# A change to a kernel

A Trainium2 kernel in raw Bass. Each change is traced through the code before it is run; then its result is given, and at the end why.

## The inputs

From the reference program:

~~~python
kernel_name = 'mk_xattn_seq_d4_seqx_r8_bd66a8'
~~~

The reference program's inputs, by name, type and shape:

~~~text
x: float32 [2, 256, 256]
ctx_2048: float32 [2, 512, 256]
mask_BxS2_ik0: int32 [2, 512]
mask_BxS2_bf1: bool [2, 512]
L0_xattn_q_w: float32 [256, 256]
L0_xattn_q_b: float32 [256]
L0_xattn_kv_w: float32 [256, 512]
L0_xattn_kv_b: float32 [512]
L0_xattn_out_w: float32 [256, 256]
L0_xattn_out_b: float32 [256]
L0_xattn_postnorm_w: float32 [256]
L0_xattn_mlp_w1: float32 [256, 1024]
L0_xattn_mlp_b1: float32 [1024]
L0_xattn_mlp_w2: float32 [1024, 256]
L0_xattn_mlp_b2: float32 [256]
L1_xattn_ln1_scale: float32 [256]
L1_xattn_ln1_offset: float32 [256]
L1_xattn_wq1: float32 [256, 2048]
L1_xattn_bq1: float32 [2048]
L1_xattn_wk1: float32 [256, 2048]
L1_xattn_bk1: float32 [2048]
L1_xattn_wv1: float32 [256, 2048]
L1_xattn_bv1: float32 [2048]
L1_xattn_wo1: float32 [2048, 256]
L1_xattn_bo1: float32 [256]
L1_xattn_bias_k1: float32 [1, 1, 16, 128]
L1_xattn_bias_v1: float32 [1, 1, 16, 128]
L1_xattn_ln2_scale: float32 [256]
L1_xattn_ln2_offset: float32 [256]
L1_xattn_wq2: float32 [256, 2048]
L1_xattn_bq2: float32 [2048]
L1_xattn_wk2: float32 [256, 2048]
L1_xattn_bk2: float32 [2048]
L1_xattn_wv2: float32 [256, 2048]
L1_xattn_bv2: float32 [2048]
L1_xattn_wo2: float32 [2048, 256]
L1_xattn_bo2: float32 [256]
L1_xattn_bias_k2: float32 [1, 1, 16, 128]
L1_xattn_bias_v2: float32 [1, 1, 16, 128]
L1_xattn_ln_mlp_scale: float32 [256]
L1_xattn_ln_mlp_offset: float32 [256]
L1_xattn_w_fc1: float32 [256, 1024]
L1_xattn_b_fc1: float32 [1024]
L1_xattn_w_fc2: float32 [1024, 256]
L1_xattn_b_fc2: float32 [256]
L2_xattn_Wq: float32 [256, 256]
L2_xattn_Wk: float32 [256, 256]
L2_xattn_Wv: float32 [256, 256]
L2_xattn_Wo: float32 [256, 256]
L2_xattn_ln_gamma: float32 [256]
L2_xattn_ln_beta: float32 [256]
L2_xattn_gate: float32 [1]
L3_xattn_ln1_w: float32 [256]
L3_xattn_ln1_b: float32 [256]
L3_xattn_q_w: float32 [256, 256]
L3_xattn_q_b: float32 [256]
L3_xattn_k_w: float32 [256, 256]
L3_xattn_k_b: float32 [256]
L3_xattn_v_w: float32 [256, 256]
L3_xattn_v_b: float32 [256]
L3_xattn_cproj_w: float32 [256, 256]
L3_xattn_cproj_b: float32 [256]
L3_xattn_ln2_w: float32 [256]
L3_xattn_ln2_b: float32 [256]
L3_xattn_fc_w: float32 [256, 1024]
L3_xattn_fc_b: float32 [1024]
L3_xattn_proj_w: float32 [1024, 256]
L3_xattn_proj_b: float32 [256]
~~~

## The kernel

This version passes the check below. Parts that the changes do not touch are left out, as marked.

~~~python
from contextlib import ExitStack
import numpy as np
import concourse.bass as bass
from concourse import mybir
F32 = mybir.dt.float32
F32R = mybir.dt.float32r
I32 = mybir.dt.int32
U8 = mybir.dt.uint8
ALU = mybir.AluOpType
ACT = mybir.ActivationFunctionType
AX = mybir.AxisListType
P = 128
B = 2
Q = 256
S = 512
D = 256
KT = D // P
ROWS = B * Q
RT = ROWS // P
CT = B * S // P
H = 16
DN = D // H
DW = 128
# ... lines 24 to 28 left out
def raw(ap):
    return ap.bitcast(F32)
class Ring:
# ... lines 32 to 34 left out
        self.full = sem(f"{name}_full")
        self.hi_done = sem(f"{name}_hi_done")
        self.free = [sem(f"{name}_free{i}") for i in range(self.n)]
        self.regular = regular
    def bank(self, job):
        return self.banks[job % self.n]
    def wait_bank(self, pe, job, late=0):
        if self.regular or job >= self.n:
            pe.wait_ge(self.free[job % self.n], job // self.n + late)
    def wait_evacuated(self, engine, job, late=0):
        engine.wait_ge(self.free[job % self.n], job // self.n + 1 + late)
    def freed_by(self, job):
        return self.free[job % self.n]
def product3(nc, out, lhs, rhs, start, stop, loose=False):
    (lh, ll), (rh, rl) = lhs, rhs
    nc.tensor.matmul(out, lh, rh, start=start, stop=False, skip_group_check=loose)
    nc.tensor.matmul(out, lh, rl, start=False, stop=False, skip_group_check=loose)
    return nc.tensor.matmul(out, ll, rh, start=False, stop=stop, skip_group_check=loose)
def both(pair, index):
    return tuple(t[index] for t in pair)
class Chain:
    def __init__(self, engine, done):
        self.engine, self.done, self.count = engine, done, 0
    def __call__(self, instruction):
        self.count += 1
        instruction.then_inc(self.done, 1)
        self.engine.wait_ge(self.done, self.count)
def row_statistics(nc, link, rows, tiles, stats, moments, shifted, eps, centred):
    for t in range(tiles):
        last = nc.vector.bn_stats(stats[:, t, :], rows[:, t, :])
# ... lines 65 to 67 left out
        last = nc.vector.bn_aggr(moments[:, t, :], stats[:, t, :])
# ... lines 69 to 75 left out
class Phase:
# ... lines 77 to 86 left out
    def sb(self, name, shape, dt=F32):
        return self.ctx.enter_context(self.nc.sbuf_tensor(f"{self.name}_{name}", shape, dt))
    def hilo(self, name, shape):
        return self.sb(name + "_hi", shape, F32R), self.sb(name + "_lo", shape, F32R)
    def psum(self, n):
        return [self.ctx.enter_context(self.nc.psum_tensor(f"{self.name}_bank{i}", [P, 512], F32)) for i in range(n)]
    def sem(self, name):
        self.sems.append(self.nc.alloc_semaphore(f"{self.name}_{name}"))
        return self.sems[-1]
    def ring(self, banks, regular=False):
        return Ring(banks, self.sem, "ring", regular)
    def block(self):
        return self.ctx.enter_context(self.nc.Block())
def transpose_context(nc, io, keep):
    with Phase(nc, "prep") as ph:
        ctx_rows = ph.sb("ctx_rows", [P, CT, D])
        ring = ph.ring(ph.psum(4))
        loaded, cleared, ident_ready = ph.sem("loaded"), ph.sem("cleared"), ph.sem("ident_ready")
        block = ph.block()
        jobs = [(keep["ctxT"], ctx_rows, kt, 4 * g) for kt in range(KT) for g in range(CT // 4)]
        jobs += [(keep["latT"], keep["x"], kt, 0) for kt in range(KT)]
        @block.sync
        def _(sp):
            sp.dma_start(ctx_rows[:, :, :], io["ctx_2048"].rearrange("b (t p) d -> p (b t) d", p=P)).then_inc(loaded, 16)
            sp.dma_start(keep["x"][:, :, :], io["x"].rearrange("b (t p) d -> p (b t) d", p=P)).then_inc(loaded, 16)
        @block.gpsimd
        def _(pool):
            nc.gpsimd.memset(keep["ident"][:, :], 0.0).then_inc(cleared, 1)
            pool.wait_ge(cleared, 1)
            nc.gpsimd.affine_select(out=keep["ident"][:, :], in_=keep["ident"][:, :], compare_op=ALU.not_equal, fill=1.0,
                                    base=0, pattern=[[-1, P]], channel_multiplier=1).then_inc(ident_ready, 1)
        @block.tensor
        def _(pe):
            pe.wait_ge(loaded, 32)
            pe.wait_ge(ident_ready, 1)
            for job, (_, rows, kt, t0) in enumerate(jobs):
                ring.wait_bank(pe, job)
                for t in range(4):
                    last = nc.tensor.transpose(ring.bank(job)[:, t * P:(t + 1) * P],
                                               rows[:, t0 + t, kt * P:(kt + 1) * P], keep["ident"][:, :])
                last.then_inc(ring.full, 1)
        @block.scalar
        def _(act):
            for job, (to, _, kt, t0) in enumerate(jobs):
                act.wait_ge(ring.full, job + 1)
                nc.scalar.copy(to[0][:, kt, t0 * P:t0 * P + 512], ring.bank(job)[:, :]).then_inc(ring.hi_done, 1)
        @block.vector
        def _(dve):
            for job, (to, _, kt, t0) in enumerate(jobs):
                dve.wait_ge(ring.hi_done, job + 1)
                nc.vector.tensor_tensor(to[1][:, kt, t0 * P:t0 * P + 512], ring.bank(job)[:, :],
                                        raw(to[0][:, kt, t0 * P:t0 * P + 512]), ALU.subtract).then_inc(ring.freed_by(job), 1)
def narrow_attention(nc, io, keep, cfg):
    name, nk, queries, sources = cfg["name"], cfg["nk"], cfg["queries"], cfg["keys"]
    nkt = nk // P
    extra = nk - S
    quads = H // 4
    units = B * quads
    OCTETS = B * KT
    with Phase(nc, name) as ph:
        w_qkv = ph.sb("w_qkv", [P, 2, 3, 512], F32R)
        w_out = ph.sb("w_out", [P, 2, 2, 512], F32R)
        bias = ph.sb("bias", [P, 8])
        out_bias = ph.sb("out_bias", [P, D])
        gate = ph.sb("gate", [P, 1])
        mask_row = ph.sb("mask_row", [1, B, nk], F32R)
        q_parts = ph.sb("q_parts", [P, 2, KT, ROWS], F32R)
        qT = [q_parts[:, part, :, :] for part in range(2)]
        kT = ph.hilo("kT", [P, KT, B * nk])
# ... lines 156 to 162 left out
        TSLOTS = 5
        probsT = ph.sb("probsT", [P, TSLOTS, 2 * nkt * P])
        flat = probsT[:, :, :].rearrange("p s n -> p (s n)")
        stage = flat[:, 0:5 * 512].rearrange("p (i n) -> p i n", i=5)
        if cfg["bias_values"]:
# ... lines 168 to 170 left out
            spread = ph.sb("spread", [P, 2, H, H])
            wide_loaded, spread_clear, spread_ready = ph.sem("wide_loaded"), ph.sem("spread_clear"), ph.sem("spread_ready")
        mask_raw = flat[0:1, 5 * 512:5 * 512 + B * S].bitcast(cfg["mask_dtype"])[:, 0:B * S]
        neg_max, row_sum, inverse = (ph.sb(n, [P, small_slots]) for n in ("neg_max", "row_sum", "inverse"))
        attended = [ph.sb("attended_hi", [P, quads, ROWS], F32R), q_parts[:, :, :, :].rearrange("p s k n -> p (s k) n")]
        slot_width = -(-nk // 512) * 512
        score_banks = score_slots * slot_width // 512
        banks = ph.psum(8 - score_banks)
        scores = ph.ctx.enter_context(nc.psum_tensor(f"{name}_scores", [P, score_slots, slot_width], F32))
        ring = ph.ring(banks)
# ... lines 181 to 202 stand in the diff
        HEADS = units * 4
        def key_source(part, kt, b, c0, n):
            src, per = (sources[0], S) if c0 < S else (sources[1], extra)
            at = b * per + (c0 if c0 < S else c0 - S)
            return src[part][:, kt, at:at + n]
# ... lines 208 to 211 left out
        for t in range(HEADS):
            if product_before(t) is not None:
# ... lines 214 to 216 left out
        def slot_scores(m):
            return scores[:, m % score_slots, 0:nk]
        job_of = {what: u0 + i for i, what in enumerate(order)}
        o0 = u0 + len(order)
        by_act = lambda g, c: (c + (g if tj % 2 else 0)) % 2 == 0
# ... lines 222 to 230 stand in the diff
                    sp.dma_start(out_bias[:, :], io[cfg["out_bias"]].partition_broadcast(P)).then_inc(small_loaded, 16)
            if cfg["bias_values"]:
# ... lines 233 to 253 stand in the diff
                for a in range(2):
                    for c, (kp, qp) in enumerate(((0, 0), (0, 1), (1, 0))):
                        row = 64 * a + 16 * c
                        for to, of, at, n in ((k_stack[r][row:row + 16, :, :], k_dram[kp], b * nk, nk),
                                              (q_stack[r][row:row + 16, a:8:2, :], q_dram[qp], b * Q, Q)):
                            heads = of[kt * P:(kt + 1) * P, at:at + n].rearrange("(t a r) n -> a r t n", a=2, r=DN)[a]
                            sp.dma_start(raw(to), heads).then_inc(stack_loaded[r], 16)
                    row = 64 * a + 48
                    sp.dma_start(raw(k_stack[r][row:row + 1, :, :]),
                                 mask_dram[0:1, b:b + 1, :].broadcast_to([1, 4, nk])).then_inc(stack_loaded[r], 16)
        stack_dmas = 14
# ... lines 265 to 275 stand in the diff
                    nc.gpsimd.memset(raw(q_stack[r][64 * a + 32:64 * a + 64, a:8:2, :]), 1.0).then_inc(cleared[r], 1)
                pool.wait_ge(cleared[r], 2)
                if r:
                    pool.wait_ge(ring.full, u0)
                nc.gpsimd.memset(raw(k_stack[r][:, :, :]), 0.0).then_inc(cleared[r], 1)
            for m in range(2 * HEADS):
                slot, small = m % probs_slots, m % small_slots
                if m % 2 == 0:
                    pool.wait_ge(exp_done, m + 2)
                    nc.gpsimd.tensor_tensor(inverse[:, small:small + 2], row_sum[:, small:small + 2],
                                            minus_one[:, 0:2], ALU.pow).then_inc(inverse_done, 1)
                    pool.wait_ge(inverse_done, m // 2 + 1)
                nc.gpsimd.tensor_scalar(probs[:, slot, :], probs[:, slot, :], inverse[:, small:small + 1], 1.0,
# ... lines 289 to 308 stand in the diff
                pe.wait_ge(w_lo, 3)
                ring.wait_bank(pe, job)
                for t in range(2):
                    for kt in range(KT):
                        last = product3(nc, ring.bank(job)[:, t * D:(t + 1) * D],
                                        [key_source(part, kt, b, (t0 + t) * P, P) for part in range(2)],
                                        [t_[:, kt, :] for t_ in wv], kt == 0, kt == KT - 1)
                last.then_inc(ring.full, 1)
            if cfg["bias_values"]:
# ... lines 318 to 323 left out
                last.then_inc(ring.full, 1)
            def transpose_head(g):
                pe.wait_ge(normed, 2 * g + 2)
                for c in range(tj):
# ... lines 328 to 333 left out
                    last.then_inc(ring.full, 1)
            def product_v(unit):
# ... lines 336 to 338 left out
                for back in range(ring.n):
                    ring.wait_evacuated(pe, unit_copies(unit)[-1 - back])
                for kt in range(nkt):
                    for j in range(4):
                        g = 4 * unit + j
                        moving = probsT[:, g % TSLOTS, :].rearrange("p (t k n) -> p t k n", t=2, k=nkt)[:, :, kt, :]
                        last = nc.tensor.matmul(ring.bank(job)[32 * j:32 * j + 32, 0:Q],
                                                v[:, b * nkt + kt, 32 * (4 * quad + j):32 * (4 * quad + j) + 32],
                                                moving, start=kt == 0, stop=kt == nkt - 1)
                last.then_inc(ring.full, 1)
            for g in range(HEADS + LAG):
# ... lines 350 to 363 left out
                if t >= 0:
                    if product_before(t) is not None:
# ... lines 366 to 369 left out
            pe.wait_ge(w_lo, 5)
            for t in range(RT):
                job = o0 + t
                ring.wait_bank(pe, job)
                for quad in range(quads):
# ... lines 375 to 400 stand in the diff
                for t in range(2):
                    last = nc.scalar.copy(v[:, b * nkt + t0 + t, :].rearrange("p (h d) -> p h d", h=H)[:, :, 0:DN],
                                          ring.bank(job)[:, t * D:(t + 1) * D].rearrange("p (h d) -> p h d", h=H))
                last.then_inc(ring.freed_by(job), 1)
            if cfg["bias_values"]:
                act.wait_ge(ring.full, m0 + 1)
                nc.scalar.copy(keep["bias_values"][:, :, :].rearrange("h i n -> h (i n)"),
                               ring.bank(m0)[0:H, 0:2 * D]).then_inc(ring.freed_by(m0), 1)
            def evacuate(t):
                if product_before(t) is not None:
                    high_v(product_before(t))
                for c in range(tj):
                    if by_act(t, c):
                        job = job_of["T", t, c]
                        act.wait_ge(ring.full, job + 1)
                        nc.scalar.copy(probsT[:, t % TSLOTS, c * 512:(c + 1) * 512],
                                       ring.bank(job)[:, :]).then_inc(ring.freed_by(job), 1)
            def high_v(unit):
                job = job_of["V", unit, 0]
                b, quad = divmod(unit, quads)
                act.wait_ge(ring.full, job + 1)
                nc.scalar.activation(attended[0][:, quad, b * Q:(b + 1) * Q], ring.bank(job)[:, 0:Q], ACT.Identity,
                                     bias=bias[:, 4 + quad:5 + quad]).then_inc(ring.hi_done, 1)
            for g in range(HEADS + LAG):
                if g < HEADS:
                    for m in (2 * g, 2 * g + 1):
                        small = m % small_slots
                        act.wait_ge(max_done, m + 1)
                        if m >= probs_slots:
                            act.wait_ge(ring.full, job_of["T", (m - probs_slots) // 2, tj - 1] + 1)
                        nc.scalar.activation(probs[:, m % probs_slots, :], slot_scores(m), ACT.Exp,
                                             bias=neg_max[:, small:small + 1],
                                             accum_out=row_sum[:, small:small + 1]).then_inc(exp_done, 1)
                if g >= LAG:
                    evacuate(g - LAG)
            high_v(units - 1)
# ... lines 437 to 447 stand in the diff
            nc.vector.tensor_scalar(mask_row[0:1, :, 0:S], mask_raw[0:1, :].rearrange("o (b s) -> o b s", b=B), 0.0, MASKED,
                                    ALU.is_equal, ALU.mult).then_inc(mask_ready, 1)
            dve.wait_ge(bias_ready, 1)
            def low(job, nth, out, col, n):
# ... lines 452 to 461 stand in the diff
                for i in range(2):
                    last = nc.vector.tensor_tensor(spread[:, i, :, :].rearrange("p a b -> p (a b)")[:, 0:H * H:H + 1],
                                                   wide_cols[:, i, 3, :], wide_cols[:, i, 2, :], ALU.subtract)
                last.then_inc(spread_ready, 1)
# ... lines 466 to 473 stand in the diff
                    for m in (2 * g, 2 * g + 1):
                        small = m % small_slots
                        dve.wait_ge(scores_full, m + 1)
                        nc.vector.tensor_reduce(neg_max[:, small:small + 1], slot_scores(m), AX.X, ALU.max,
                                                negate=True).then_inc(max_done, 1)
                if t >= 0:
                    if product_before(t) is not None:
                        low_v(product_before(t))
                    for c in range(tj):
                        if not by_act(t, c):
                            job = job_of["T", t, c]
                            dve.wait_ge(ring.full, job + 1)
                            nc.vector.tensor_copy(probsT[:, t % TSLOTS, c * 512:(c + 1) * 512],
                                                  ring.bank(job)[:, :]).then_inc(ring.freed_by(job), 1)
# ... lines 488 to 494 left out
            for t in range(RT):
                job = o0 + t
                rows = (keep["x"] if cfg["in_place"] else keep["sum"])[:, t, :]
                dve.wait_ge(ring.full, job + 1)
                nc.vector.scalar_tensor_tensor(rows, ring.bank(job)[:, 0:D], gate[:, 0:1] if cfg["gated"] else 1.0, rows,
                                               ALU.mult, ALU.add).then_inc(ring.freed_by(job), 1)
def normalised_rows(nc, io, keep, name, lnp, out, eps, context=False):
    with Phase(nc, name) as ph:
        parts = NormParts(ph, lnp, CT if context else RT)
        rows = ph.sb("ctx_rows", [P, CT, D]) if context else keep["x"]
        rows_loaded = ph.sem("rows_loaded")
        ring = ph.ring(ph.psum(4))
        block = ph.block()
        @block.sync
        def _(sp):
            parts.load(sp, io)
            if context:
                sp.dma_start(rows[:, :, :], io["ctx_2048"].rearrange("b (t p) d -> p (b t) d", p=P)).then_inc(rows_loaded, 16)
        @block.gpsimd
        def _(pool):
            parts.root(nc, pool)
        @block.tensor
        def _(pe):
            parts.transpose(nc, pe, ring, keep)
        @block.scalar
        def _(act):
            parts.scale(nc, act, ring)
        @block.vector
        def _(dve):
            link = Chain(dve, parts.dve_done)
            if context:
                dve.wait_ge(rows_loaded, 16)
            parts.normalise(nc, dve, link, rows, eps, True)
            parts.split(nc, dve, link, ring, out)
# ... lines 529 to 534 stand in the diff
        self.shifted, self.power, self.rstd = ph.sb("shifted", [P, tiles]), ph.sb("power", [P, tiles]), ph.sb("rstd", [P, tiles])
        self.scale_shift = ph.sb("scale_shift", [P, 4])
# ... lines 537 to 571 stand in the diff
    def split(self, nc, dve, link, ring, out):
        for job, (kt, t0) in enumerate(self.jobs, self.first):
            hi, lo, whole = (t[:, kt, t0 * P:t0 * P + 512] for t in (*out, self.whole))
            dve.wait_ge(ring.hi_done, job + 1)
            link(nc.vector.tensor_copy(hi, whole))
            nc.vector.tensor_tensor(lo, whole, raw(hi), ALU.subtract).then_inc(ring.freed_by(job), 1)
def mlp(nc, io, keep, cfg):
    with Phase(nc, cfg["name"]) as ph:
        parts = NormParts(ph, cfg["lnp"])
        stage = ph.sb("stage", [P, 8, 512])
# ... lines 582 to 584 left out
        hT = ph.hilo("hT", [P, KT, ROWS])
# ... lines 586 to 588 left out
        ring = ph.ring(ph.psum(4))
        loaded = [ph.sem(f"loaded{i}") for i in range(4)]
        small_loaded, w_hi, w_lo = ph.sem("small_loaded"), ph.sem("w_hi"), ph.sem("w_lo")
        stored = keep["stored"]
        block = ph.block()
        w1 = [t[:, 0:4, :].rearrange("p (k s) n -> p k (s n)", k=KT) for t in w]
        w2 = [t[:, 4:8, :].rearrange("p s (g n) -> p (s g) n", g=2) for t in w]
        rows = keep[cfg["rows"]]
# ... lines 597 to 599 left out
        def _(sp):
            parts.load(sp, io)
            for i in range(4):
                sp.dma_start(stage[:, 2 * i:2 * i + 2, :], io[cfg["w"]][:, 2 * i:2 * i + 2, :]).then_inc(loaded[i], 16)
            sp.dma_start(b1[:, :], io[cfg["b1"]]).then_inc(small_loaded, 16)
            sp.dma_start(b2[:, :], io[cfg["b2"]].partition_broadcast(P)).then_inc(small_loaded, 16)
            if fold:
                fold.load(sp, io)
            if cfg["out"] is not None:
                for t in range(RT):
                    ring.wait_evacuated(sp, down0 + t)
                    sp.dma_start(io["out"].rearrange("b (t p) d -> p (b t) d", p=P)[:, t, :], keep["x"][:, t, :]).then_inc(stored, 16)
                sp.wait_ge(stored, 16 * RT)
        @block.gpsimd
        def _(pool):
            parts.root(nc, pool)
            if fold:
                fold.multiply(nc, pool)
        @block.tensor
        def _(pe):
            parts.transpose(nc, pe, ring, keep)
            for m in range(FT):
                job = up0 + m
                if m == 0:
                    ring.wait_evacuated(pe, 0)
                    ring.wait_evacuated(pe, 1)
                pe.wait_ge(w_lo, 4)
                ring.wait_bank(pe, job)
                for kt in range(KT):
                    last = product3(nc, ring.bank(job)[:, :], [t[:, kt, m * P:(m + 1) * P] for t in w1],
                                    [t[:, kt, :] for t in hT], kt == 0, kt == KT - 1)
                last.then_inc(ring.full, 1)
            pe.wait_ge(w_lo, 8)
            for t in range(RT):
                job = down0 + t
                ring.wait_bank(pe, job)
                for f in range(FT):
                    if t == 0:
                        ring.wait_evacuated(pe, up0 + f)
                    last = product3(nc, ring.bank(job)[:, 0:D], [x[:, f, t * P:(t + 1) * P] for x in hidden],
                                    [x[:, f, :] for x in w2], f == 0, f == FT - 1)
                last.then_inc(ring.full, 1)
        @block.scalar
        def _(act):
            for i in range(8):
                act.wait_ge(loaded[i // 2], 16)
                nc.scalar.copy(w[0][:, i, :], stage[:, i, :]).then_inc(w_hi, 1)
            parts.scale(nc, act, ring)
            act.wait_ge(small_loaded, 32)
            for m in range(FT):
                job = up0 + m
                act.wait_ge(ring.full, job + 1)
                if m >= 2:
                    ring.wait_evacuated(act, job - 2)
                nc.scalar.activation(activated[:, m % 2, :], ring.bank(job)[:, :], cfg["gelu"],
                                     bias=b1[:, m:m + 1]).then_inc(ring.hi_done, 1)
        @block.vector
        def _(dve):
            link = Chain(dve, parts.dve_done)
# ... lines 659 to 681 left out
class BiasKeyFold:
    def __init__(self, ph):
        self.wq = [ph.sb(f"fold_wq{i}", [P, KT, H * DW]) for i in range(2)]
        self.bias_k = [ph.sb(f"fold_bias_k{i}", [P, H * DW]) for i in range(2)]
        self.loaded = [ph.sem(f"fold_loaded{i}") for i in range(2)]
        self.multiplied = ph.sem("fold_multiplied")
    def load(self, sp, io):
        for i in range(2):
            sp.dma_start(self.bias_k[i][:, :], io[f"L1_bias_k{i + 1}"].partition_broadcast(P)).then_inc(self.loaded[i], 16)
            sp.dma_start(self.wq[i][:, :, :], io[f"L1_wq{i + 1}"].rearrange("(k p) n -> p k n", p=P)).then_inc(self.loaded[i], 16)
# ... lines 692 to 703 left out
def wide_attention(nc, io, keep, cfg):
# ... lines 705 to 707 left out
    scale = float(DW) ** -0.5
    PROJ = [("q", 0), ("q", 1), ("k", 0, 0), ("k", 0, 1), ("k", 1, 0), ("k", 1, 1)] + [("v", t) for t in range(0, CT, 2)]
    SHARES = [PROJ[0:3], PROJ[3:6], PROJ[6:8], PROJ[8:10]]
    FIRST = PROJ[2:]
    with Phase(nc, name) as ph:
        stage = [ph.sb(f"stage{j}", [P, 2048]) for j in range(2)]
# ... lines 714 to 720 left out
        out_bias = ph.sb("out_bias", [P, D])
# ... lines 722 to 728 left out
        parts = NormParts(ph, f"L1_ln{i}p", first=len(FIRST))
# ... lines 730 to 733 left out
        ring = ph.ring(banks)
        loaded, small_loaded = [ph.sem(f"loaded{j}") for j in range(2)], ph.sem("small_loaded")
        pool_done, w_ready, wo_ready = ph.sem("pool_done"), ph.sem("w_ready"), ph.sem("wo_ready")
        cols_scaled, out_done, scores_full = ph.sem("cols_scaled"), ph.sem("out_done"), ph.sem("scores_full")
        max_done, exp_done, normed, dve_done = ph.sem("max_done"), ph.sem("exp_done"), ph.sem("normed"), ph.sem("dve_done")
# ... lines 739 to 741 left out
        block = ph.block()
# ... lines 743 to 745 left out
        for item in FIRST + ["norm0", "norm1", "bias_scores"] + PROJ[0:2]:
# ... lines 747 to 767 left out
        def _(sp):
            for c in FIRST_ORDER:
                sp.dma_start(stage[0][:, c * 512:(c + 1) * 512],
                             io[f"L1_w{i}"][0][:, c * 512:(c + 1) * 512]).then_inc(first_loaded[c], 16)
                if c == 1:
                    parts.load(sp, io)
                    sp.dma_start(cols[:, :, :], io[f"L1_cols{i}"]).then_inc(small_loaded, 16)
                    sp.dma_start(bk[:, :], io[f"L1_bk{i}"]).then_inc(small_loaded, 16)
                    sp.dma_start(out_bias[:, :], io[f"L1_bo{i}"].partition_broadcast(P)).then_inc(small_loaded, 16)
            for p in range(1, PAIRS):
                if p == 2:
                    sp.wait_ge(first_lo, 3)
                if p >= 2:
                    sp.wait_ge(wo_ready, p - 1)
                sp.dma_start(stage[p % 2][:, :], io[f"L1_w{i}"][p]).then_inc(loaded[p % 2], 16)
        @block.gpsimd
        def _(pool):
            link = Chain(pool, pool_done)
            nc.gpsimd.memset(ones[:, :], 1.0).then_inc(ones_set, 1)
            parts.root(nc, pool)
            for p in range(PAIRS):
# ... lines 789 to 801 left out
                part = stage[j][:, 1536:2048]
# ... lines 803 to 806 left out
        def _(pe):
            def project(p, item):
                j, job = p % 2, job_of[p, item]
                wq, wk, wv = ([t[:, c * 512:(c + 1) * 512].rearrange("p (k n) -> p k n", k=KT) for t in w[j]] for c in range(3))
# ... lines 811 to 826 left out
            def score(g):
# ... lines 828 to 830 left out
                for qt in range(2):
                    at = b * Q + qt * P
# ... lines 833 to 908 left out
                last = nc.tensor.transpose(ring.bank(job)[0:H, t * P:(t + 1) * P], bias_probs[:, t, :], keep["ident"][:, :])
# ... lines 910 to 912 left out
                last = nc.tensor.matmul(sums[:, t, :], bias_probsT[:, t * P:(t + 1) * P], keep["bias_values"][:, i - 1, :],
                                        start=False, stop=True, skip_group_check=True)
# ... lines 915 to 927 left out
        def _(act):
# ... lines 929 to 971 left out
        def _(dve):
            link = Chain(dve, dve_done)
            highs = [0]
            def low(job, out, column, n=512):
                highs[0] += 1
                dve.wait_ge(ring.hi_done, highs[0])
                source = ring.bank(job)[:, 0:n]
                if column is None:
                    nc.vector.tensor_tensor(out[1], source, raw(out[0]), ALU.subtract).then_inc(ring.freed_by(job), 1)
                else:
                    nc.vector.scalar_tensor_tensor(out[1], source, column, raw(out[0]), ALU.add,
                                                   ALU.subtract).then_inc(ring.freed_by(job), 1)
            def low_weights(n, c):
                dve.wait_ge(first_hi, n)
                part = np.s_[:, c * 512:(c + 1) * 512]
                nc.vector.scalar_tensor_tensor(w[0][1][part], stage[0][part], 1.0 if c else scale, raw(w[0][0][part]),
                                               ALU.mult, ALU.subtract).then_inc(first_lo, 1)
            norm_link = Chain(dve, parts.dve_done)
# ... lines 990 to 994 left out
            nc.vector.tensor_scalar(cols[:, 0, :], cols[:, 0, :], scale, None, ALU.mult).then_inc(cols_scaled, 1)
            dve.wait_ge(cols_scaled, 1)
            dve.wait_ge(ones_set, 1)
            dve.wait_ge(parts.normed_ready, 1)
# ... lines 999 to 1007 left out
            dve.wait_ge(ring.hi_done, highs[0])
# ... lines 1009 to 1013 left out
            for g in range(LAST + 2):
# ... lines 1015 to 1027 left out
                if g <= LAST:
# ... lines 1029 to 1032 left out
                    for qt in range(2):
                        nc.vector.tensor_scalar(probs[:, s, qt, :], probs[:, s, qt, :], inverse[:, qt:qt + 1], None,
                                                ALU.mult).then_inc(normed, 1)
# ... lines 1036 to 1044 left out
def program(nc, io):
    with ExitStack() as ctx:
        def sb(name, shape, dt=F32):
            return ctx.enter_context(nc.sbuf_tensor(name, shape, dt))
        keep = {"x": sb("x_rows", [P, RT, D]), "sum": sb("sum_rows", [P, RT, D]), "ident": sb("ident", [P, P]),
                "bias_scores": sb("bias_scores", [P, RT, H]), "neg_bias_scores": sb("neg_bias_scores", [P, RT, H]),
                "bias_values": sb("bias_values", [H, 2, D]), "folded": sb("folded", [P, 2, KT, H])}
        for name, n in (("ctxT", B * S), ("latT", ROWS)):
            keep[name] = sb(name + "_hi", [P, KT, n], F32R), sb(name + "_lo", [P, KT, n], F32R)
        keep["stored"] = ctx.enter_context(nc.semaphore("stored"))
        keep["hT"] = keep["latT"]
# ... lines 1056 to 1062 stand in the diff
            cfg = dict(name=f"L1a{i}", index=i)
# ... lines 1064 to 1103 stand in the diff
    a = {name: np.asarray(value) for name, value in inputs.items()}
    def tiles(w):
        return w.reshape(-1, P, w.shape[1]).transpose(1, 0, 2)
    def columns(vector):
        return vector.reshape(-1, P).T
    def padded_heads(w):
        out = np.zeros((H, 32, w.shape[1]), w.dtype)
        out[:, 0:DN] = w.reshape(H, DN, -1)
        return out.reshape(H * 32, -1)
    def narrow(q, k, v, o):
        return np.concatenate([tiles(w).reshape(P, -1, 512) for w in (q, k, v, padded_heads(o))], axis=1)
# ... lines 1115 to 1142 left out
    for n in (1, 2):
        wq, wk, wv, wo = (a[f"L1_xattn_w{m}{n}"] for m in "qkvo")
# ... lines 1145 to 1151 left out
    arrays, io = {}, {}
    for name, value in t.items():
        arrays[f"in_{name}"] = np.ascontiguousarray(value)
        io[name] = nc.dram_tensor(f"in_{name}", value.shape, mybir.dt.from_np(value.dtype), kind="ExternalInput").ap()
    io["out"] = nc.dram_tensor("out_x", (B, Q, D), F32, kind="ExternalOutput").ap()
# ... lines 1157 to 1159 left out
~~~

## The check

Each version is built for the chip and then run in the instruction-level simulator with its race detector on. The run must end, and the outputs must be finite and agree with the reference within bounds. A version can fail by a data race, a semaphore race, a deadlock, NaN or inf, wrong values, a read of memory that it has not written, or a refusal by the build. The simulator fills memory that was never written with NaN and refuses most reads of bytes that still belong to an earlier tile.

## Change 1, to the kernel above

~~~diff
--- before.py
+++ after.py
@@ -181,22 +181,25 @@
         q_dram = nc.dram_tensor(f"{name}_q_dram", [2, D, ROWS], F32).ap()
         k_dram = nc.dram_tensor(f"{name}_k_dram", [2, D, B * nk], F32).ap()
         mask_dram = nc.dram_tensor(f"{name}_mask_dram", [1, B, nk], F32).ap()
-        written = [ph.sem(f"written{i}") for i in range(KT)]
+        written = [ph.sem(f"written{o}") for o in range(OCTETS)]
         loaded, small_loaded = [ph.sem(f"loaded{i}") for i in range(5)], ph.sem("small_loaded")
-        q_scaled, w_hi, w_lo = ph.sem("q_scaled"), ph.sem("w_hi"), ph.sem("w_lo")
+        w_hi, w_lo = ph.sem("w_hi"), ph.sem("w_lo")
         zeroed, padded, cleared, mask_ready, gate_ready, resid_ready = ph.sem("zeroed"), ph.sem("padded"), [ph.sem(f"cleared{i}") for i in range(2)], ph.sem("mask_ready"), ph.sem("gate_ready"), ph.sem("resid_ready")
         stack_loaded = [ph.sem(f"stack_loaded{i}") for i in range(2)]
         scores_full, max_done, exp_done = ph.sem("scores_full"), ph.sem("max_done"), ph.sem("exp_done")
         inverse_done, normed, dve_done, bias_ready = ph.sem("inverse_done"), ph.sem("normed"), ph.sem("dve_done"), ph.sem("bias_ready")
         block = ph.block()
+        WEIGHTS = (1, 0, 2, 3, 4)
         w = [[w_qkv[:, part, i, :] if i < 3 else w_out[:, part, i - 3, :] for i in range(5)] for part in range(2)]
         wq, wk, wv = ([w[part][i].rearrange("p (k n) -> p k n", k=KT) for part in range(2)] for i in range(3))
         wo = [w_out[:, part, :, :].rearrange("p s (g n) -> p (s g) n", g=2) for part in range(2)]
-        q_jobs = [(mt,) for mt in range(KT)]
-        k_jobs = [(mt, b, c0, n) for mt in range(KT) for b in range(B) for c0, n in ([(0, S)] + ([(S, extra)] if extra else []))]
+        key_jobs = {(mt, b): [("k", mt, b, c0, n) for c0, n in ([(0, S)] + ([(S, extra)] if extra else []))]
+                    for mt in range(KT) for b in range(B)}
+        front = key_jobs[0, 0] + key_jobs[1, 0] + (key_jobs[0, 1] if cfg["rows"] else [])
+        parts = NormParts(ph, cfg["lnp"], first=len(front)) if cfg["rows"] else None
+        front += (["rows"] * KT if parts else []) + [("q", 0), ("q", 1)] + ([] if parts else key_jobs[0, 1]) + key_jobs[1, 1]
         v_jobs = [(b, 2 * i) for b in range(B) for i in range(nkt // 2)]
-        k0 = len(q_jobs)
-        v0 = k0 + len(k_jobs)
+        v0 = len(front)
         m0 = v0 + len(v_jobs)
         u0 = m0 + (1 if cfg["bias_values"] else 0)
         tj = 2 * nkt // 4
@@ -222,9 +225,11 @@
         unit_copies = lambda unit: [job_of["T", 4 * unit + j, c] for j in range(4) for c in range(tj)]
         @block.sync
         def _(sp):
-            for i in range(5):
+            for i in WEIGHTS:
                 sp.dma_start(stage[:, i, :], io[cfg["w"]][:, i, :]).then_inc(loaded[i], 16)
-                if i == 0:
+                if i == WEIGHTS[0]:
+                    if parts:
+                        parts.load(sp, io)
                     sp.dma_start(bias[:, :], io[cfg["bias"]]).then_inc(small_loaded, 16)
                     sp.dma_start(mask_raw[:, :], io[cfg["mask"]]).then_inc(small_loaded, 16)
                     sp.dma_start(gate[:, :], io[cfg["gate"]].partition_broadcast(P)).then_inc(small_loaded, 16)
@@ -233,21 +238,17 @@
                 for i in range(2):
                     sp.dma_start(wide_cols[:, i, :, :], io[f"L1_cols{i + 1}"]).then_inc(wide_loaded, 16)
                     sp.dma_start(wide_wo[i], io[f"L1_wo{i + 1}"].rearrange("(h p) n -> p h n", p=P)).then_inc(wide_loaded, 16)
-            for kt in range(KT):
-                ring.wait_evacuated(sp, kt)
-                k_last = k0 + (kt + 1) * len(k_jobs) // KT - 1
-                ring.wait_evacuated(sp, k_last)
-                for part in range(2):
-                    rows = slice(kt * P, (kt + 1) * P)
-                    sp.dma_start(q_dram[part, rows, :], raw(qT[part][:, kt, :])).then_inc(written[kt], 16)
-                    sp.dma_start(k_dram[part, rows, :], raw(kT[part][:, kt, :])).then_inc(written[kt], 16)
-                if kt == 0:
-                    sp.wait_ge(mask_ready, 1)
-                    sp.dma_start(mask_dram, raw(mask_row[:, :, :])).then_inc(written[kt], 16)
             for o in range(OCTETS):
                 b, kt, r = o // KT, o % KT, o % 2
-                if b == 0:
-                    sp.wait_ge(written[kt], 64 if kt else 80)
+                ring.wait_evacuated(sp, max(front.index(("q", kt)), front.index(key_jobs[kt, b][-1])))
+                rows = slice(kt * P, (kt + 1) * P)
+                for part in range(2):
+                    for of, at, n, to in ((qT[part][:, kt, :], b * Q, Q, q_dram), (kT[part][:, kt, :], b * nk, nk, k_dram)):
+                        sp.dma_start(to[part, rows, at:at + n], raw(of[:, at:at + n])).then_inc(written[o], 16)
+                if o == 0:
+                    sp.wait_ge(mask_ready, 1)
+                    sp.dma_start(mask_dram, raw(mask_row[:, :, :])).then_inc(written[o], 16)
+                sp.wait_ge(written[o], 64 if o else 80)
                 sp.wait_ge(cleared[r], 3)
                 if o >= 2:
                     sp.wait_ge(scores_full, 16 * (o - 1))
@@ -265,11 +266,14 @@
         @block.gpsimd
         def _(pool):
             nc.gpsimd.memset(minus_one[:, :], -1.0)
-            nc.gpsimd.memset(raw(mask_row[:, :, :]), 0.0)
-            nc.gpsimd.memset(v[:, :, :], 0.0).then_inc(padded, 1)
-            if cfg["bias_values"]:
-                nc.gpsimd.memset(spread[:, :, :, :], 0.0).then_inc(spread_clear, 1)
+            nc.gpsimd.memset(raw(mask_row[:, :, :]), 0.0).then_inc(padded, 1)
             for r in range(2):
+                if r:
+                    nc.gpsimd.memset(v[:, :, :], 0.0).then_inc(padded, 1)
+                    if parts:
+                        parts.root(nc, pool)
+                    if cfg["bias_values"]:
+                        nc.gpsimd.memset(spread[:, :, :, :], 0.0).then_inc(spread_clear, 1)
                 nc.gpsimd.memset(raw(q_stack[r][:, :, :]), 0.0).then_inc(zeroed, 1)
                 pool.wait_ge(zeroed, r + 1)
                 for a in range(2):
@@ -289,20 +293,24 @@
                                         ALU.mult, ALU.mult).then_inc(normed, 1)
         @block.tensor
         def _(pe):
-            for job, (mt,) in enumerate(q_jobs):
-                pe.wait_ge(w_lo, 1)
+            for job, item in enumerate(front):
+                if item == "rows":
+                    if job == parts.first:
+                        parts.transpose(nc, pe, ring, keep)
+                    continue
                 ring.wait_bank(pe, job)
+                kind, mt = item[0:2]
+                pe.wait_ge(w_lo, 2 if kind == "q" else 1)
+                if kind == "q" and parts:
+                    for back in range(KT):
+                        ring.wait_evacuated(pe, parts.first + back)
                 for kt in range(KT):
-                    last = product3(nc, ring.bank(job)[:, :], [t[:, kt, mt * P:(mt + 1) * P] for t in wq],
-                                    [t[:, kt, :] for t in queries], kt == 0, kt == KT - 1)
-                last.then_inc(ring.full, 1)
-            for i, (mt, b, c0, n) in enumerate(k_jobs):
-                job = k0 + i
-                pe.wait_ge(w_lo, 2)
-                ring.wait_bank(pe, job)
-                for kt in range(KT):
-                    last = product3(nc, ring.bank(job)[:, 0:n], [t[:, kt, mt * P:(mt + 1) * P] for t in wk],
-                                    [key_source(part, kt, b, c0, n) for part in range(2)], kt == 0, kt == KT - 1)
+                    if kind == "q":
+                        out, moving, weight = ring.bank(job)[:, :], [t[:, kt, :] for t in queries], wq
+                    else:
+                        b, c0, n = item[2:]
+                        out, moving, weight = ring.bank(job)[:, 0:n], [key_source(part, kt, b, c0, n) for part in range(2)], wk
+                    last = product3(nc, out, [t[:, kt, mt * P:(mt + 1) * P] for t in weight], moving, kt == 0, kt == KT - 1)
                 last.then_inc(ring.full, 1)
             for i, (b, t0) in enumerate(v_jobs):
                 job = v0 + i
@@ -375,26 +383,30 @@
                     last = product3(nc, ring.bank(job)[:, 0:D], [x[:, quad, t * P:(t + 1) * P] for x in attended],
                                     [x[:, quad, :] for x in wo], quad == 0, quad == quads - 1)
                 last.then_inc(ring.full, 1)
+        def projected(item):
+            if item[0] == "q":
+                return [t[:, item[1], :] for t in qT], ROWS, item[1]
+            kind, mt, b, c0, n = item
+            return [t[:, mt, b * nk + c0:b * nk + c0 + n] for t in kT], n, 2 + mt
         @block.scalar
         def _(act):
-            act.wait_ge(q_scaled, 1)
-            for i in range(5):
+            for i in WEIGHTS:
                 act.wait_ge(loaded[i], 16)
-                nc.scalar.copy(w[0][i], stage[:, i, :]).then_inc(w_hi, 1)
+                nc.scalar.mul(w[0][i], stage[:, i, :], 1.0 if i else cfg["scale"]).then_inc(w_hi, 1)
             act.wait_ge(small_loaded, 64)
             if cfg["gated"]:
                 nc.scalar.activation(gate[:, :], gate[:, :], ACT.Tanh).then_inc(gate_ready, 1)
             act.wait_ge(bias_ready, 1)
-            for job in range(len(q_jobs)):
+            for job, item in enumerate(front):
+                if item == "rows":
+                    if job == parts.first:
+                        parts.scale(nc, act, ring)
+                    continue
+                out, n, column = projected(item)
                 act.wait_ge(ring.full, job + 1)
-                nc.scalar.activation(qT[0][:, job, :], ring.bank(job)[:, :], ACT.Identity,
-                                     bias=bias[:, job:job + 1]).then_inc(ring.hi_done, 1)
-            for i, (mt, b, c0, n) in enumerate(k_jobs):
-                job = k0 + i
-                act.wait_ge(ring.full, job + 1)
-                nc.scalar.activation(kT[0][:, mt, b * nk + c0:b * nk + c0 + n], ring.bank(job)[:, 0:n], ACT.Identity,
-                                     bias=bias[:, 2 + mt:3 + mt]).then_inc(ring.hi_done, 1)
-            act.wait_ge(padded, 1)
+                nc.scalar.activation(out[0], ring.bank(job)[:, 0:n], ACT.Identity,
+                                     bias=bias[:, column:column + 1]).then_inc(ring.hi_done, 1)
+            act.wait_ge(padded, 2)
             for i, (b, t0) in enumerate(v_jobs):
                 job = v0 + i
                 act.wait_ge(ring.full, job + 1)
@@ -437,11 +449,15 @@
         @block.vector
         def _(dve):
             link = Chain(dve, dve_done)
-            dve.wait_ge(loaded[0], 16)
-            nc.vector.tensor_scalar(stage[:, 0, :], stage[:, 0, :], cfg["scale"], None, ALU.mult).then_inc(q_scaled, 1)
-            for i in range(5):
-                dve.wait_ge(w_hi, i + 1)
-                nc.vector.tensor_tensor(w[1][i], stage[:, i, :], raw(w[0][i]), ALU.subtract).then_inc(w_lo, 1)
+            if parts:
+                norm_link = Chain(dve, parts.dve_done)
+                parts.statistics(nc, norm_link, keep["x"], 1e-5, True)
+            for n, i in enumerate(WEIGHTS):
+                dve.wait_ge(w_hi, n + 1)
+                nc.vector.scalar_tensor_tensor(w[1][i], stage[:, i, :], 1.0 if i else cfg["scale"], raw(w[0][i]),
+                                               ALU.mult, ALU.subtract).then_inc(w_lo, 1)
+                if n == 1 and parts:
+                    parts.apply(nc, dve, keep["x"], True)
             dve.wait_ge(small_loaded, 64)
             dve.wait_ge(padded, 1)
             nc.vector.tensor_scalar(bias[:, 0:2], bias[:, 0:2], cfg["scale"], None, ALU.mult).then_inc(bias_ready, 1)
@@ -452,10 +468,13 @@
                 dve.wait_ge(ring.hi_done, nth + 1)
                 nc.vector.scalar_tensor_tensor(out[1], ring.bank(job)[:, 0:n], bias[:, col:col + 1], raw(out[0]),
                                                ALU.add, ALU.subtract).then_inc(ring.freed_by(job), 1)
-            for job in range(len(q_jobs)):
-                low(job, job, [t[:, job, :] for t in qT], job, 512)
-            for i, (mt, b, c0, n) in enumerate(k_jobs):
-                low(k0 + i, k0 + i, [t[:, mt, b * nk + c0:b * nk + c0 + n] for t in kT], 2 + mt, n)
+            for job, item in enumerate(front):
+                if item == "rows":
+                    if job == parts.first:
+                        parts.split(nc, dve, norm_link, ring, queries)
+                    continue
+                out, n, column = projected(item)
+                low(job, job, out, column, n)
             if cfg["bias_values"]:
                 dve.wait_ge(wide_loaded, 64)
                 dve.wait_ge(spread_clear, 1)
@@ -466,8 +485,8 @@
             def low_v(unit):
                 b, quad = divmod(unit, quads)
                 low(job_of["V", unit, 0], v0 + unit, [t[:, quad, b * Q:(b + 1) * Q] for t in attended], 4 + quad, Q)
-            dve.wait_ge(written[0], 80)
-            dve.wait_ge(written[1], 64)
+            for o in range(OCTETS):
+                dve.wait_ge(written[o], 64 if o else 80)
             for g in range(HEADS + LAG):
                 t = g - LAG
                 if g < HEADS:
@@ -529,6 +548,12 @@
 class NormParts:
     def __init__(self, ph, lnp, tiles=RT, first=0):
         self.lnp, self.tiles, self.first = lnp, tiles, first
+        self.jobs = [(kt, 4 * g) for kt in range(KT) for g in range(tiles // 4)]
+        self.plain = lnp is None
+        if self.plain:
+            self.whole = ph.sb("whole", [P, KT, tiles * P])
+            self.dve_done = ph.sem("norm_step")
+            return
         self.normed = ph.sb("normed", [P, tiles, D])
         self.whole = ph.sb("whole", [P, KT, tiles * P])
         self.stats, self.moments = ph.sb("stats", [P, tiles, 6]), ph.sb("moments", [P, tiles, 2])
@@ -537,35 +562,52 @@
         self.cols_loaded, self.power_set = ph.sem("cols_loaded"), ph.sem("power_set")
         self.shifted_ready, self.rstd_ready, self.normed_ready = ph.sem("shifted_ready"), ph.sem("rstd_ready"), ph.sem("normed_ready")
         self.dve_done = ph.sem("norm_step")
-        self.jobs = [(kt, 4 * g) for kt in range(KT) for g in range(tiles // 4)]
     def load(self, sp, io):
+        if self.plain:
+            return
         sp.dma_start(self.scale_shift[:, :], io[self.lnp]).then_inc(self.cols_loaded, 16)
     def root(self, nc, pool):
+        if self.plain:
+            return
         nc.gpsimd.memset(self.power[:, :], -0.5).then_inc(self.power_set, 1)
         pool.wait_ge(self.power_set, 1)
         pool.wait_ge(self.shifted_ready, 1)
         nc.gpsimd.tensor_tensor(self.rstd[:, :], self.shifted[:, :], self.power[:, :], ALU.pow).then_inc(self.rstd_ready, 1)
-    def normalise(self, nc, dve, link, rows, eps, centred):
+    def statistics(self, nc, link, rows, eps, centred):
+        if self.plain:
+            return
         row_statistics(nc, link, rows, self.tiles, self.stats, self.moments, self.shifted, eps,
                        centred).then_inc(self.shifted_ready, 1)
+    def apply(self, nc, dve, rows, centred):
+        if self.plain:
+            return
         dve.wait_ge(self.rstd_ready, 1)
         for t in range(self.tiles):
             mean = self.moments[:, t, 0:1] if centred else 0.0
             last = nc.vector.tensor_scalar(self.normed[:, t, :], rows[:, t, :], mean, self.rstd[:, t:t + 1],
                                            ALU.subtract, ALU.mult)
         last.then_inc(self.normed_ready, 1)
+    def normalise(self, nc, dve, link, rows, eps, centred):
+        self.statistics(nc, link, rows, eps, centred)
+        self.apply(nc, dve, rows, centred)
     def transpose(self, nc, pe, ring, keep):
-        pe.wait_ge(self.normed_ready, 1)
+        if not self.plain:
+            pe.wait_ge(self.normed_ready, 1)
+        rows = keep["x"] if self.plain else self.normed
         for job, (kt, t0) in enumerate(self.jobs, self.first):
             ring.wait_bank(pe, job)
             for t in range(4):
                 last = nc.tensor.transpose(ring.bank(job)[:, t * P:(t + 1) * P],
-                                           self.normed[:, t0 + t, kt * P:(kt + 1) * P], keep["ident"][:, :])
+                                           rows[:, t0 + t, kt * P:(kt + 1) * P], keep["ident"][:, :])
             last.then_inc(ring.full, 1)
     def scale(self, nc, act, ring):
-        act.wait_ge(self.cols_loaded, 16)
+        if not self.plain:
+            act.wait_ge(self.cols_loaded, 16)
         for job, (kt, t0) in enumerate(self.jobs, self.first):
             act.wait_ge(ring.full, job + 1)
+            if self.plain:
+                nc.scalar.copy(self.whole[:, kt, t0 * P:t0 * P + 512], ring.bank(job)[:, :]).then_inc(ring.hi_done, 1)
+                continue
             nc.scalar.activation(self.whole[:, kt, t0 * P:t0 * P + 512], ring.bank(job)[:, :], ACT.Identity,
                                  bias=self.scale_shift[:, 2 + kt:3 + kt],
                                  scale=self.scale_shift[:, kt:kt + 1]).then_inc(ring.hi_done, 1)
@@ -1056,7 +1098,7 @@
         transpose_context(nc, io, keep)
         narrow_attention(nc, io, keep, dict(
             name="L0a", nk=S + Q, queries=keep["latT"], keys=[keep["ctxT"], keep["latT"]], mask="mask_ik0", mask_dtype=I32,
-            w="L0_w", bias="L0_bias", out_bias="L0_bo", gate="L2_gate", gated=False, scale=1.0 / DN, in_place=False, bias_values=True))
+            w="L0_w", bias="L0_bias", out_bias="L0_bo", gate="L2_gate", gated=False, scale=1.0 / DN, in_place=False, bias_values=True, rows=False))
         mlp(nc, io, keep, dict(name="L0m", rows="sum", lnp="L0_lnp", eps=1e-6, centred=False, w="L0_wm", b1="L0_b1", b2="L0_b2",
                                gelu=ACT.Gelu_apprx_tanh, out=None, fold=True))
         for i in (1, 2):
@@ -1064,40 +1106,17 @@
             wide_attention(nc, io, keep, cfg)
         mlp(nc, io, keep, dict(name="L1m", rows="x", lnp="L1_lnmp", eps=1e-5, centred=True, w="L1_wm", b1="L1_b1", b2="L1_b2",
                                gelu=ACT.Gelu, out=None, fold=False))
-        plain_rows(nc, keep)
         with Phase(nc, "L2") as ph:
             audT = ph.hilo("audT", [P, KT, B * S])
             normalised_rows(nc, io, keep, "L2c", "L2_lnp", audT, 1e-5, context=True)
             narrow_attention(nc, io, keep, dict(
-                name="L2a", nk=S, queries=keep["hT"], keys=[audT], mask="mask_bf1", mask_dtype=U8,
+                name="L2a", nk=S, rows=True, lnp=None, queries=keep["hT"], keys=[audT], mask="mask_bf1", mask_dtype=U8,
                 w="L2_w", bias="L2_bias", out_bias="L2_bo", gate="L2_gate", gated=True, scale=DN ** -0.5, in_place=True, bias_values=False))
-        normalised_rows(nc, io, keep, "L3q", "L3_ln1p", keep["hT"], 1e-5)
         narrow_attention(nc, io, keep, dict(
-            name="L3a", nk=S, queries=keep["hT"], keys=[keep["ctxT"]], mask="mask_bf1", mask_dtype=U8,
+            name="L3a", nk=S, rows=True, lnp="L3_ln1p", queries=keep["hT"], keys=[keep["ctxT"]], mask="mask_bf1", mask_dtype=U8,
             w="L3_w", bias="L3_bias", out_bias="L3_bo", gate="L2_gate", gated=False, scale=DN ** -0.5, in_place=True, bias_values=False))
         mlp(nc, io, keep, dict(name="L3m", rows="x", lnp="L3_ln2p", eps=1e-5, centred=True, w="L3_wm", b1="L3_b1", b2="L3_b2",
                                gelu=ACT.Gelu_apprx_tanh, out="out", fold=False))
-def plain_rows(nc, keep):
-    with Phase(nc, "L2q") as ph:
-        ring = ph.ring(ph.psum(4))
-        block = ph.block()
-        @block.tensor
-        def _(pe):
-            for kt in range(KT):
-                for t in range(RT):
-                    last = nc.tensor.transpose(ring.bank(kt)[:, t * P:(t + 1) * P], keep["x"][:, t, kt * P:(kt + 1) * P],
-                                               keep["ident"][:, :])
-                last.then_inc(ring.full, 1)
-        @block.scalar
-        def _(act):
-            for kt in range(KT):
-                act.wait_ge(ring.full, kt + 1)
-                nc.scalar.copy(keep["hT"][0][:, kt, :], ring.bank(kt)[:, :]).then_inc(ring.hi_done, 1)
-        @block.vector
-        def _(dve):
-            for kt in range(KT):
-                dve.wait_ge(ring.hi_done, kt + 1)
-                nc.vector.tensor_tensor(keep["hT"][1][:, kt, :], ring.bank(kt)[:, :], raw(keep["hT"][0][:, kt, :]), ALU.subtract)
 def kernel(**inputs):
     import concourse.bacc as bacc
     from concourse.bass_utils import run_bass_kernel_spmd as run
~~~

### Trace

1. Hunks in order.
 - Phase set-up: `written` grows from KT=2 to OCTETS=4 semaphores, `q_scaled` goes, `WEIGHTS` sets the load order, `front` replaces `q_jobs` and `k_jobs`, and `parts` appears for `rows` phases.
 - Sync: weights are issued in `WEIGHTS` order. The q/k spill to `q_dram`/`k_dram` moves inside the octet loop, per batch `b`.
 - GpSimd: the `v` and `spread` memsets and `parts.root` move to r=1; `padded` reaches 2.
 - Tensor: one loop over `front`, with an optional row transpose.
 - Scalar: the scale folds into `nc.scalar.mul`; one loop over `front`; `padded` is waited at 2.
 - Vector: low parts of weights by `scalar_tensor_tensor`; a `front` loop; waits on all four `written` before the head loop.
 - `NormParts`: `plain` mode, and `statistics` and `apply` split.
 - `program`: `plain_rows` and L3q removed; cfg gains `rows` and `lnp`.

2. Job numbering in L0a (nk=768, extra=256, rows=False). `parts` is None because `cfg["rows"]` is tested before `cfg["lnp"]` is read. `front` = key(0,0) twice, key(1,0) twice, q0, q1, key(0,1) twice, key(1,1) twice. That is jobs 0 to 9, and v0=10. The old count was 2 + 2·2·2 = 10, so `m0`, `u0` and `o0` do not move.

3. Weights in L0a. ScalarE runs i = 1, 0, 2, 3, 4, each after `act.wait_ge(loaded[i], 16)`. The n-th copy raises `w_hi` to n+1, and DVE waits `w_hi, n + 1` over the same tuple.
 - Is `wq` ready for a q job? `pe.wait_ge(w_lo, 2 if kind == "q" else 1)`: the first low part is `wk`, the second is `wq`. It closes.
 - `stage[:, 0, :]` is no longer changed in place. Hi is the rounded scale·stage and lo is stage·scale − hi, so the pair still sums to the scaled weight. The operands are SBUF tensors, legal for ScalarE and VectorE.
 - `wv` is waited at `w_lo, 3` and `wo` at 5. Those counts still match.

4. GpSimd memsets. `mask_row` raises `padded` to 1, and DVE waits 1 before writing `mask_row`. `v` raises it to 2 at r=1. Does the `v` memset sit behind something that needs `v`? It precedes `pool.wait_ge(ring.full, u0)`, which comes later in r=1, and r=0 has no such wait. ScalarE waits `padded, 2` before its `v` copies. `spread` is cleared before the same wait. No cycle here.

5. Spill for octets 0 and 1 in L0a. o=0 has b=0, kt=0: `max(front.index(("q", 0)), front.index(key_jobs[0, 0][-1]))` = max(4, 1) = 4. DVE handles `front` in order and frees job 4's bank after the earlier low parts. There are four DMAs of 16, plus the mask, making 80, which equals the wait. o=1 has kt=1: max(5, 3) = 5 and 64. Both then wait `cleared[r], 3` and load `stack_loaded[r]`. Each octet has its own `written`, and SP waits the full count before reading DRAM back, as the Trainium skill's DMA page asks of a DMA that reads what an earlier one wrote.

6. Octet 2 on the sync queue: b=1, kt=0, evacuation of max(4, 7) = 7, four DMAs, `written[2]` at 64. Then `sp.wait_ge(cleared[r], 3)` holds, and `if o >= 2: sp.wait_ge(scores_full, 16 * (o - 1))` asks for `scores_full` ≥ 16. Only after that do the stack loads of octet 2 go out. Octet 3 follows in the same Python loop, so its four DMAs, the only increments of `written[3]`, are issued only after `scores_full` has reached 16.

7. Who raises `scores_full`, and does that depend on `written[3]`? DVE reads scores in the head loop: `dve.wait_ge(scores_full, m + 1)`, then `tensor_reduce(neg_max...)` raising `max_done`. Ahead of that loop now stands `for o in range(OCTETS): dve.wait_ge(written[o], 64 if o else 80)`, with o=3 included. So DVE issues no maximum until `written[3]` is 64.

8. Can TensorE fill 16 score tiles without DVE? `slot_scores(m)` uses `scores[:, m % score_slots, 0:nk]`. PSUM has 8 banks, and `banks = ph.psum(8 - score_banks)` must leave some for the ring. With nk=768, `slot_width` is 1024, two banks per slot, so at most 3 slots fit. With nk=512, at most 7. Sixteen scores therefore reuse slots. The guard on reuse lies in the left-out lines of the tensor loop. But reusing a slot needs its reader finished, and the readers are the DVE maximum and the Exp, which itself waits `max_done, m + 1`. At most scores 0 to 2 can be written before one waits for slot 0's readers.

9. Could the tensor loop go on some other way? If reuse were unguarded, TensorE would overwrite scores that DVE and ScalarE still read, and the version before the change would race; it passes, so the guard exists. Nor does GpSimd raise it: its head loop waits `exp_done`. Other `scores_full` increments would have to sit in the left-out lines, yet DVE pairs score m with count m+1, so the count is one per score.

10. The cycle in L0a: SP at o=2 waits `scores_full` ≥ 16. TensorE stops after at most 3 scores, waiting for a slot. ScalarE's Exp waits `max_done` ≥ 1. DVE waits `written[3]` ≥ 64. `written[3]` waits for SP to pass o=2. Before the change, all `written` DMAs were issued ahead of the octet loop, so DVE's waits were met with no scores at all.

11. Is something met earlier? Space: L0a has `parts` None and gains no buffer, only semaphores (net +1). L2a and L3a gain `whole` (4 KiB) and, in L3a, `normed` (4 KiB). They have nk=512 against 768, which makes `kT` 8 KiB, `probsT` 10 KiB and the stacks smaller, and no `spread`. L2a also carries `audT` (16 KiB), and the sum stays under what L0a frees. A refusal for space is unlikely.

12. `plain` mode, briefly. The transposes read `keep["x"]`, resident since the prep phase, and `split` needs `dve_done` and `whole`, both made before the early `return`. In `split`, `link` is `norm_link`, created under `if parts`. TensorE's q jobs wait for `parts.first + back` to be evacuated. This closes, but L2a lies after the stop in L0a.

13. Weighing. The cycle of steps 6 to 10 does not depend on timing, since each wait is unconditional, and L0a is the first attention phase run. No race or bad read shows before it. The forecast is a deadlock: the run stops with DVE on `written[3]` and SP on `scores_full`.

Verdict before the run: it deadlocks (chance of passing: 3 in 100).

### Result

The version deadlocked.

~~~text
DeadlockException: Deadlock detected!
simulate(): machine quiescent with 45 timeline(s) still parked — deadlock:
  core 0 I-1675: parked on SemWait { wait: SyncWait { sync_type: semaphore, id: 132, ant_name: Some("L0a_max_done"), wait_mode: sem_ge_imm, wait_value: Some(1), wait_reg: None }, receive_overhead_ns: 8 }
  core 0 I-2017: parked on SemWait { wait: SyncWait { sync_type: semaphore, id: 113, ant_name: Some("L0a_written3"), wait_mode: sem_ge_imm, wait_value: Some(64), wait_reg: None }, receive_overhead_ns: 11 }
  core 0 I-216: parked on SemWait { wait: SyncWait { sync_type: semaphore, id: 131, ant_name: Some("L0a_scores_full"), wait_mode: sem_ge_imm, wait_value: Some(16), wait_reg: None }, receive_overhead_ns: 0 }
  core 0 I-272: parked on SemWait { wait: SyncWait { sync_type: semaphore, id: 133, ant_name: Some("L0a_exp_done"), wait_mode: sem_ge_imm, wait_value: Some(2), wait_reg: None }, receive_overhead_ns: 35 }
[cut]
~~~

## Trying a fix

Step 10 found this cycle: the message parks one wait on `L0a_written3` at 64, one on `L0a_scores_full` at 16, and others on `L0a_max_done` and `L0a_exp_done`. The repair must issue the octet 3 spill before that score wait; DVE's early guard stays.

~~~diff
--- before.py
+++ after.py
@@ -239,6 +239,6 @@
                     sp.dma_start(wide_cols[:, i, :, :], io[f"L1_cols{i + 1}"]).then_inc(wide_loaded, 16)
                     sp.dma_start(wide_wo[i], io[f"L1_wo{i + 1}"].rearrange("(h p) n -> p h n", p=P)).then_inc(wide_loaded, 16)
-            for o in range(OCTETS):
-                b, kt, r = o // KT, o % KT, o % 2
+            def spill(o):
+                b, kt = divmod(o, KT)
                 ring.wait_evacuated(sp, max(front.index(("q", kt)), front.index(key_jobs[kt, b][-1])))
                 rows = slice(kt * P, (kt + 1) * P)
@@ -246,4 +246,11 @@
                     for of, at, n, to in ((qT[part][:, kt, :], b * Q, Q, q_dram), (kT[part][:, kt, :], b * nk, nk, k_dram)):
                         sp.dma_start(to[part, rows, at:at + n], raw(of[:, at:at + n])).then_inc(written[o], 16)
+            for o in range(OCTETS):
+                b, kt, r = o // KT, o % KT, o % 2
+                if b == 0:
+                    spill(o)
+                elif kt == 0:
+                    for later in range(o, OCTETS):
+                        spill(later)
                 if o == 0:
                     sp.wait_ge(mask_ready, 1)
~~~

Octets 2 and 3 now spill after octet 1's stack loads and before any score wait, so DVE's four waits need no score. Each `written` still receives 64, or 80 with the mask, and no buffer grows. The main risk is a second fault in L2a or L3a, where the `plain` path and the row jobs have not yet run; a left-out wait could also close another cycle. Chance of passing: 77 in 100.

The patched version passed the check.

The run confirms that the waits now close in L0a and that L2a and L3a, which share the code, pass too; the patched version was not run on a chip. It cures the fault: SP issues all of batch 1's spills before its first `scores_full` wait. Octet 3's spill no longer follows octet 2's stack loads. Another place for DVE's guard would be `low_v`, which overwrites `q_parts` through `attended[1]`, with one wait there per octet; that was not run, and where `low_v` falls among the heads rests on left-out lines (`product_before`).

## Why change 1 failed

An increment must not be queued behind a wait that needs it. The rule comes from the code: SP issues its queue in order, and these waits are unconditional. Before the change, every `written` DMA was issued ahead of the octet loop.

A chip would hang too (not run): the Trainium skill's page on debugging hangs lists unsatisfiable semaphore waits as a cause.

The trace in hindsight. The forecast was right, by the true cause. Steps 6 and 7 decided it, and step 10 joins them.

Step 11's "makes `kT` 8 KiB" is the saving: `ph.hilo` makes two tensors of 8 KiB, 16 KiB together, against 24 KiB in L0a. So is "`probsT` 10 KiB": 5 × 2 × 4 × 128 × 4 bytes is 20 KiB, against 30 KiB in L0a. Its space verdict was a guess from those sums, though the patched version was built and passed.

Which bank step 5's job 4 uses rests on the ring size, which is not printed. Steps 8 and 9 infer the slot guard and the single increment, which would stand in left-out lines; the wait still parked on `scores_full` agrees with them, since the count never got that far.

To carry over. When stores that feed a semaphore are moved into a loop that also waits on a consumer's progress, list the waits ahead of each increment on that queue, and check that no consumer needs a later trip's increment before it makes that progress.
